# A change to a kernel

A Trainium2 kernel in raw Bass. Each change is traced through the code before it is run; then its result is given, and at the end why.

## The inputs

From the reference program:

~~~python
kernel_name = 'mk_decoder_postln_d2_seqx_r4_847a3f'
~~~

The reference program's inputs, by name, type and shape:

~~~text
x: float32 [16, 128, 512]
ctx_512: float32 [16, 128, 128]
L0_attn_wq: float32 [512, 512]
L0_attn_bq: float32 [512]
L0_attn_wk: float32 [128, 512]
L0_attn_bk: float32 [128]
L0_attn_wv: float32 [128, 512]
L0_attn_bv: float32 [128]
L0_attn_wo: float32 [512, 512]
L0_attn_bo: float32 [512]
L0_xattn_Wq: float32 [2048, 512]
L0_xattn_w_kc_q: float32 [16, 128, 384]
L0_xattn_w_kc_kv: float32 [16, 128, 128]
L0_xattn_W_qr: float32 [16, 384, 64]
L0_xattn_W_kr: float32 [16, 128, 64]
L0_xattn_Wo: float32 [512, 2048]
L0_ffn_w1: float32 [1408, 512]
L0_ffn_w2: float32 [1408, 512]
L0_ffn_w3: float32 [512, 1408]
L1_attn_Wqkv: float32 [512, 1536]
L1_attn_bqkv: float32 [1536]
L1_attn_Wout: float32 [512, 512]
L1_attn_bout: float32 [512]
L1_attn_slopes: float32 [16]
L1_xattn_Wq: float32 [512, 512]
L1_xattn_Wkv_expand: float32 [1024, 128]
L1_xattn_Wout: float32 [512, 512]
L1_ffn_gate_weight: float32 [8, 512]
L1_ffn_gate_up_weights: float32 [8, 704, 512]
L1_ffn_down_weights: float32 [8, 512, 352]
L1_ffn_shared_gate_up: float32 [1408, 512]
L1_ffn_shared_down: float32 [512, 704]
~~~

## The kernel

This version passes the check below. Parts that the changes do not touch are left out, as marked.

~~~python
import concourse.bass as bass
from concourse import mybir
from contextlib import ExitStack
F32 = mybir.dt.float32
F32R = mybir.dt.float32r
U32 = mybir.dt.uint32
ALU = mybir.AluOpType
ACT = mybir.ActivationFunctionType
AX = mybir.AxisListType.X
P = 128
B = 16
DM = 512
C = DM // P
GT = 4
G = B // GT
N = GT * P
H = 16
D = DM // H
KV = 4
XH = 16
XR = 64
XQ = 384
F0 = 1408
NF0 = F0 // P
E = 8
SN = P
MOST = B * P // SN
TILES = (2 * B * P - E) // SN + E
SLOTS = TILES * SN
F1 = 352
NE = E + 2
FT = [128, 128, 96]
EPS = 1e-5
# ... lines 34 to 36 left out
    def __init__(self, sb, i):
        self.six, self.mv = sb(f"six{i}", [P, 6]), sb(f"mv{i}", [P, 2])
        self.ve, self.rs, self.spare = sb(f"ve{i}", [P, 1]), sb(f"rs{i}", [P, 1]), sb(f"spare{i}", [P, 2])
class Transposer:
    def __init__(self, S, xth, xtl, sem, bank_of):
        self.S, self.xth, self.xtl, self.bank_of = S, xth, xtl, bank_of
        self.full, self.hi, self.lo = sem("xt_full"), sem("xt_hi"), sem("xt_lo")
    def on_pe(self, pe, t):
        S = self.S
        for c in range(C):
            m = pe.transpose(S.bank[self.bank_of(t)][:, c * P:(c + 1) * P], S.X[:, t, c * P:(c + 1) * P], S.ident[:, :])
        m.then_inc(self.full, 1)
    def on_act(self, act, t):
        act.wait_ge(self.full, t + 1)
        act.activation(self.xth[:, :, t * P:(t + 1) * P], four(self.S.bank[self.bank_of(t)]), ACT.Copy).then_inc(self.hi, 1)
    def on_dve(self, dve, t):
        dve.wait_ge(self.hi, t + 1)
        cols = slice(t * P, (t + 1) * P)
        dve.tensor_tensor(self.xtl[:, :, cols], four(self.S.bank[self.bank_of(t)]), f32(self.xth[:, :, cols]),
                          ALU.subtract).then_inc(self.lo, 1)
class Chain:
    def __init__(self, eng, sem):
        self.eng, self.sem, self.base, self.k = eng, sem, 0, 0
    def mark(self, ins):
        ins.then_inc(self.sem, 1)
        self.k += 1
        return self.base + self.k
    def link(self, ins):
        self.eng.wait_ge(self.sem, self.mark(ins))
    def wait(self, value):
        self.eng.wait_ge(self.sem, value)
    def turn(self, start, g, per):
        self.base, self.k = start + g * per, 0
def products(pe, out, wh, wl, xh, xl, first, last, **kw):
    pe.matmul(out, wh, xh, start=first, stop=False, **kw)
    pe.matmul(out, wh, xl, start=False, stop=False, **kw)
    return pe.matmul(out, wl, xh, start=False, stop=last, **kw)
class Ahead:
    def __init__(self, ctx, nc):
        words = DM + 3 * P + 3 * XR + P + DM
        sb = lambda n, shape, dt=F32: ctx.enter_context(nc.sbuf_tensor(f"ahead_{n}", shape, dt))
        self.krh, self.krl = sb("krh", [P, XH * XR], F32R), sb("krl", [P, XH * XR], F32R)
        self.kv = sb("kv", [P, B, P])
        self.folds = ExitStack()
        self.fold = [self.folds.enter_context(nc.sbuf_tensor(f"ahead_fold{i}", [P, words], F32)) for i in range(2)]
        self.kr = self.fold[1][:, 0:XH * XR]
class Late:
    def __init__(self, S, sb, sem, rows):
        self.S, self.rows = S, rows
        self.st = [Stats(sb, f"_late{i}") for i in range(len(rows))]
        self.ve, self.rs, self.chain, self.normed = sem("late_ve"), sem("late_rs"), sem("late_chain"), sem("late_normed")
    def on_dve_stats(self, dve):
        ch = Chain(dve, self.chain)
        for st, row in zip(self.st, self.rows):
            norm_stats(dve, ch, self.S.X[:, row, :], st, self.S).then_inc(self.ve, 1)
    def on_pool(self, pool):
        for k, st in enumerate(self.st):
            pool.wait_ge(self.ve, k + 1)
            pool.tensor_tensor(out=st.rs[:, :], in0=st.ve[:, :], in1=self.S.mhalf[:, :], op=ALU.pow).then_inc(self.rs, 1)
    def on_dve_normalize(self, dve):
        for k, (st, row) in enumerate(zip(self.st, self.rows)):
            dve.wait_ge(self.rs, k + 1)
            x = self.S.X[:, row, :]
            dve.tensor_scalar(x, x, st.mv[:, 0:1], st.rs[:, 0:1], ALU.subtract, ALU.mult).then_inc(self.normed, 1)
    def wait_row(self, eng, row):
        if row in self.rows:
            eng.wait_ge(self.normed, self.rows.index(row) + 1)
class Pair:
    def __init__(self, ctx, nc):
        sb = lambda n, shape, dt=F32: ctx.enter_context(nc.sbuf_tensor(f"pair_{n}", shape, dt))
        self.xgh, self.xgl = sb("xgh", [P, C, N], F32R), sb("xgl", [P, C, N], F32R)
        self.wqh, self.wql = sb("wqh", [P, C, DM], F32R), sb("wql", [P, C, DM], F32R)
        self.decay_kv = [sb(n, [P, C, DM], F32R) for n in ("wkh", "wkl", "wvh", "wvl")]
        first, second, third, fourth = self.decay_kv
        self.causal_kv = [first[:, i:i + 1, :] for i in range(C)]
        self.causal_o = (second, fourth)
        self.cgh, self.cgl = third[:, 0, :], third[:, 1, :]
        self.qt, self.kt = sb("qt", [P, 2, C, N]), sb("kt", [P, 2, C, N])
        self.v = sb("v", [P, 2, GT, H * D])
class Phase:
    def __init__(self, nc, name):
        self.nc, self.name, self.ctx, self.sems = nc, name, ExitStack(), []
    def __enter__(self):
        return self
    def sb(self, name, shape, dt=F32):
        return self.ctx.enter_context(self.nc.sbuf_tensor(f"{self.name}_{name}", shape, dt))
    def sem(self, name):
        self.sems.append(self.ctx.enter_context(self.nc.semaphore(f"{self.name}_{name}")))
        return self.sems[-1]
# ... lines 126 to 129 left out
                def _(sp):
                    for s in self.sems[0::5]:
                        sp.sem_clear(s)
                @block.scalar
                def _(act):
                    for s in self.sems[1::5]:
                        act.sem_clear(s)
                @block.vector
                def _(dve):
                    for s in self.sems[2::5]:
                        dve.sem_clear(s)
                @block.gpsimd
                def _(pool):
                    for s in self.sems[3::5]:
                        pool.sem_clear(s)
                @block.tensor
                def _(pe):
                    for s in self.sems[4::5]:
                        pe.sem_clear(s)
        self.ctx.__exit__(*exc)
def four(bank):
    return bank[:, :].rearrange("p (c n) -> p c n", n=P)
def f32(ap):
    return ap.bitcast(F32)
def norm_stats(dve, ch, row, st, S):
    dve.tensor_copy(st.spare[:, 0:1], S.mhalf[:, :])
    ch.link(dve.bn_stats(out=st.six[:, :], in_=row))
    dve.tensor_copy(st.spare[:, 1:2], S.mhalf[:, :])
    ch.link(dve.bn_aggr(out=st.mv[:, :], in_=st.six[:, :]))
    return dve.tensor_scalar(st.ve[:, :], st.mv[:, 1:2], EPS, None, ALU.add)
def attention_phase(nc, S, kind, w):
# ... lines 161 to 166 left out
    NPP = 2 if soft else 4
# ... lines 168 to 304 left out
        def bank_of(e):
            return S.bank[8 - NPP + place[e] % NPP]
        def wait_freed(eng, e):
            if e in act_frees:
                eng.wait_ge(free_a, act_frees[e])
            else:
                eng.wait_ge(free_d, dve_frees[e])
        def unit_banks(h):
            return S.psum[:, 2 * h:2 * h + 2, :].rearrange("p a (j n) -> p (a j) n", n=P)
        def tokens(b):
            return slice((b % GT) * P, (b % GT + 1) * P)
# ... lines 316 to 379 left out
            def bias_row(b, h):
                pool.wait_ge(pp_full, place[("x", b, h)] + 1)
                row = S.X[:, GT * b + h, :]
                pool.tensor_tensor(out=row, in0=row, in1=bor[:, :], op=ALU.add).then_inc(x_biased, 1)
# ... lines 384 to 409 left out
            def split(p):
                src, hi, lo = pieces[p]
                n = src.shape[1] * src.shape[2]
                if kind == "gqa" and p == 1:
                    act.wait_ge(ws_turned, C + 1)
                    act.activation(flat(hi), S.bank[4], ACT.Copy).then_inc(ws_hi, 1)
                else:
                    act.wait_ge(ws_in[p % 2], 16 * (p // 2 + p % 2))
                    act.activation(flat(hi), ws[p % 2][:, 0:n], ACT.Copy).then_inc(ws_hi, 1)
            def split_q():
                for c in range(C):
                    if kind == "gqa":
                        act.wait_ge(ws_turned, c + 1)
                        act.activation(wqh[:, c, :], S.bank[c], ACT.Copy).then_inc(wq_hi, 1)
                    else:
                        act.wait_ge(wq_in[c], 16)
                        act.activation(wqh[:, c, :], ws[0][:, c * DM:(c + 1) * DM], ACT.Copy).then_inc(wq_hi, 1)
# ... lines 427 to 441 left out
            def ternary_quarter(g):
                act.dma_start(tw[:, :, :, :], S.ternary[:, :, :, g * P:(g + 1) * P]).then_inc(tw_in, 16)
# ... lines 444 to 509 left out
            def split(p):
                src, hi, lo = pieces[p]
                n = src.shape[1] * src.shape[2]
                dve.wait_ge(ws_hi, p)
                if kind == "gqa" and p == 1:
                    whole = S.bank[4]
                else:
                    dve.wait_ge(ws_in[p % 2], 16 * (p // 2 + p % 2))
                    whole = ws[p % 2][:, 0:n]
                dve.tensor_tensor(flat(lo), whole, f32(flat(hi)), ALU.subtract).then_inc(ws_lo, 1)
            def constants():
                if kind == "decay":
                    dve.wait_ge(const_hi, 1)
                    upper16 = S.upper[:, :].unsqueeze(1).broadcast_to((P, H, P))
                    ch.link(dve.tensor_tensor(dec[:, :, :], dec[:, :, :], upper16, ALU.mult))
            def normalize(b):
                s = st[b % 2]
                row = S.X[:, b, :]
                dve.wait_ge(rs_done, b + 1)
                dve.tensor_scalar(row, row, s.mv[:, 0:1], s.rs[:, 0:1], ALU.subtract, ALU.mult).then_inc(x_normed, 1)
            def split_q():
                for c in range(C):
                    dve.wait_ge(wq_hi, c + 1)
                    if kind == "gqa":
                        whole = S.bank[c]
                    else:
                        dve.wait_ge(wq_in[c], 16)
                        whole = ws[0][:, c * DM:(c + 1) * DM]
                    dve.tensor_tensor(wql[:, c, :], whole, f32(wqh[:, c, :]), ALU.subtract).then_inc(wq_lo, 1)
                if n_loads:
                    dve.wait_ge(const_in, 16 * n_loads)
            def biases():
                ch.link(dve.tensor_tensor(bt[:, :], bqk[:, :], brp[:, 0, :], ALU.mult))
                ch.link(dve.tensor_tensor(bsw[:, :], bsw[:, :], brp[:, 1, :], ALU.mult))
                ch.link(dve.tensor_tensor(bqk[:, :], bsw[:, :], bt[:, :], ALU.add))
# ... lines 545 to 805 left out
def latent_phase(nc, S, w):
    T = XH // 2
    GB = 2
    NG = B // GB
    NT = GB * P
    CB = DM + 3 * P + 3 * XR + P + DM
    with Phase(nc, "latent") as phase:
# ... lines 813 to 891 left out
        BANKED = ("x", "c", "q", "k", "fm", "fc", "fv")
# ... lines 893 to 907 left out
        def wait_freed(eng, e):
            if e in act_frees:
                eng.wait_ge(free_a, act_frees[e])
            else:
                eng.wait_ge(free_d, dve_frees[e])
        def pair(i):
            return S.psum[:, 2 * i:2 * i + 2, :].rearrange("p a (j n) -> p (a j) n", n=P)
        def folded(s):
            out, at = [], 0
            for n in (DM, 3 * P, 3 * XR, P, DM):
                out.append(fold[s][:, at:at + n])
                at += n
            return out
        def half_dst(what, b, i):
            if what == "x":
                cols = slice(i * P, (i + 1) * P)
                return xgh[:, :, cols], xgl[:, :, cols]
            if what == "c":
                return kvh[:, :], kvl[:, :]
            if what == "fc":
                cols = slice(b * XR, (b + 1) * XR)
                return ch_[:, :, cols], cl_[:, :, cols]
            return vh[:, b, :], vl[:, XH - 1 - b, :]
        def half_src(what, bank):
            if what == "x":
                return four(bank)
            if what == "c":
                return bank[:, 0:NT]
            if what == "fc":
                return bank[:, 0:C * XR].rearrange("p (c r) -> p c r", r=XR)
            return bank
        def wait_half_free(eng, e):
            what, b, i = e
            if what == "x" and i == 0 and b:
                eng.wait_ge(pp_full, place[("q", b - 1, 3)] + 1)
            if what == "c" and b:
                eng.wait_ge(pp_full, place[("k", b - 1, 3)] + 1)
# ... lines 945 to 947 left out
        def _(sp):
            MID, LATE = DM, DM + 3 * P + 3 * XR
# ... lines 950 to 961 left out
        def _(pool):
            late.on_pool(pool)
            for k in range(B - 1):
                pool.wait_ge(ve_done, k + 1)
                pool.tensor_tensor(out=st[k % 2].rs[:, :], in0=st[k % 2].ve[:, :], in1=S.mhalf[:, :],
                                   op=ALU.pow).then_inc(rs_done, 1)
# ... lines 968 to 1007 left out
            def rotate(lo, hi):
                n = hi - lo
                rows, a1, a2 = kv[:, lo:hi, :], t1[:, 0:n, :], t2[:, 0:n, :]
                for s in range(2):
                    to, fro = (slice(k * (P // 2), (k + 1) * (P // 2)) for k in (s, 1 - s))
                    sn = kvr[:, 1, to].unsqueeze(1).broadcast_to((P, n, P // 2))
                    a = dve.tensor_tensor(a1[:, :, to], rows[:, :, fro], sn, ALU.mult)
                ch.link(a)
                ch.link(dve.tensor_tensor(a2, rows, kvr[:, 0, :].unsqueeze(1).broadcast_to((P, n, P)), ALU.mult))
                dve.tensor_tensor(rows, a1, a2, ALU.add).then_inc(kv_rot, 1)
            def normalize(k, b):
                s = st[k % 2]
                row = S.X[:, b, :]
                dve.wait_ge(rs_done, k + 1)
                dve.tensor_scalar(row, row, s.mv[:, 0:1], s.rs[:, 0:1], ALU.subtract, ALU.mult)
# ... lines 1023 to 1166 left out
def ternary_ffn_phase(nc, S, w):
    J = NF0
    with Phase(nc, "ternary") as phase:
        sb, sem = phase.sb, phase.sem
        xth, xtl = sb("xth", [P, C, B * P], F32R), sb("xtl", [P, C, B * P], F32R)
        RB = 3
# ... lines 1173 to 1192 left out
        def over_tokens(eng, body):
            body(0, True)
            with eng.Fori(1, G) as g:
                body(g, False)
        @block.sync
        def _(sp):
            for j in range(J):
                if j >= RB:
                    sp.wait_ge(quant, 3 * (j - RB + 1))
                sp.dma_start(raw[:, j % RB, :, :], S.ternary[:, j, :, :]).then_inc(raw_in[j % RB], 16)
# ... lines 1203 to 1242 left out
            dve.tensor_reduce(tot[:, :], S.tern_part[:, :].rearrange("p (g m) -> p m g", m=3), AX,
                              ALU.add).then_inc(summed, 1)
            dve.wait_ge(total, 1)
            for m in range(3):
                for s in range(2):
                    sign = 0.5 if s == 0 else -0.5
                    dve.tensor_scalar(thr[:, m, s:s + 1], yb[0][:, m:m + 1], sign / (F0 * DM), sign * 1e-8,
                                      ALU.mult, ALU.add).then_inc(thr_done, 1)
            dve.wait_ge(thr_done, 6)
            def compare(j):
                for m in range(3):
                    dve.wait_ge(below_done, 3 * j + m + 1)
                    dve.scalar_tensor_tensor(out=wq[:, j, m, :], in0=raw[:, j % RB, m, :], scalar=thr[:, m, 0:1],
                                             in1=below[:, m, :], op0=ALU.is_gt, op1=ALU.subtract).then_inc(quant, 1)
            for t in range(GT):
                xt.on_dve(dve, t)
            compare(0)
            def stats(g, i):
                norm_stats(dve, ch, S.X[:, g * GT + i, :], st[i], S).then_inc(ve_done, 1)
            def normalize(g, i):
                row = S.X[:, g * GT + i, :]
                dve.wait_ge(rs_done, g * GT + (i + 1))
                dve.tensor_scalar(row, row, st[i].mv[:, 0:1], st[i].rs[:, 0:1], ALU.subtract, ALU.mult)
            def body(g, first):
                if not first:
                    ch.turn(0, g - 1, 2 * GT)
                for j in range(J + 1):
                    if first and j < J:
                        for t in beside[j]:
                            xt.on_dve(dve, t)
                        if j == 0:
                            compare(1)
                    if j < J:
                        dve.wait_ge(sig_done, g * J + (j + 1))
                        dve.wait_ge(up_full, g * J + (j + 1))
                        if j >= 2:
                            dve.wait_ge(hh_done, g * J + (j - 1))
                        dve.tensor_tensor(hf[:, j % 2, :], sg[:, j % 2, :], up[j % 2][:, :], ALU.mult).then_inc(hf_done, 1)
                    if j >= 1:
                        q = (j - 1) % 2
                        dve.wait_ge(hh_done, g * J + j)
                        dve.tensor_tensor(hl[:, q, :], hf[:, q, :], f32(hh[:, q, :]), ALU.subtract).then_inc(hl_done, 1)
                    if first and j == 1:
                        late.on_dve_stats(dve)
                    if first and j == 3:
                        late.on_dve_normalize(dve)
                    if first and j + 2 < J:
                        compare(j + 2)
                    if not first and 1 <= j <= GT:
                        stats(g - 1, j - 1)
                    if not first and GT < j <= 2 * GT:
                        normalize(g - 1, j - GT - 1)
                for i in range(GT):
                    row = S.X[:, g * GT + i, :]
                    dve.wait_ge(down_done, g * (J * GT) + ((J - 1) * GT + i + 1))
                    dve.tensor_tensor(row, row, yb[i][:, :], ALU.add).then_inc(y_free, 1)
                dve.wait_ge(y_free, g * GT + GT)
            over_tokens(dve, body)
        @block.tensor
        def _(pe):
            pe.wait_ge(summed, 1)
            pe.matmul(yb[0][:, 0:3], S.ones_f[:, :], tot[:, :], start=True, stop=True).then_inc(total, 1)
            for t in range(GT):
                xt.on_pe(pe, t)
            pe.wait_ge(xt.lo, GT)
            pe.wait_ge(thr_done, 6)
            def body(g, first):
                toks = bass.ds(g * N, N)
                def ups(dst, m, j):
                    if first:
                        pe.wait_ge(quant, 3 * j + m + 1)
                    for c in range(C):
                        for n, x in enumerate((xth, xtl)):
                            a = pe.matmul(dst[:, :], wq[:, j, m, c * P:(c + 1) * P], x[:, c, toks],
                                          start=c == 0 and n == 0, stop=c == C - 1 and n == 1)
                    return a
                def down(j):
                    pe.wait_ge(hl_done, g * J + (j + 1))
                    if first:
                        pe.wait_ge(quant, 3 * j + 3)
                    for i in range(GT):
                        for n, h in enumerate((hh, hl)):
                            a = pe.matmul(yb[i][:, :], h[:, j % 2, i * P:(i + 1) * P], wq[:, j, 2, :],
                                          start=j == 0 and n == 0, stop=j == J - 1 and n == 1)
                        a.then_inc(down_done, 1)
                for j in range(J):
                    if j >= 2:
                        pe.wait_ge(sig_done, g * J + (j - 1))
                    ups(gate[j % 2], 0, j).then_inc(gate_full, 1)
                    if j >= 2:
                        pe.wait_ge(hf_done, g * J + (j - 1))
                    if first:
                        for t in beside[j]:
                            late.wait_row(pe, t)
                            xt.on_pe(pe, t)
                        if j == 2:
                            pe.wait_ge(xt.lo, 2 * GT)
                    if j >= 2:
                        down(j - 2)
                    if first and j >= 2 and beside[j]:
                        pe.wait_ge(xt.lo, beside[j][-1] + 1)
                    ups(up[j % 2], 1, j).then_inc(up_full, 1)
                down(J - 2)
                down(J - 1)
                if first:
                    pe.wait_ge(xt.lo, B)
            over_tokens(pe, body)
        blocks.close()
def shared_ffn_phase(nc, S, w):
    WE = 2 * F1 * C + len(FT) * DM
    J = 3
    Q = 2 * J
    EXTRA = DM // 2
    WIDE = [2 * J * P, 2 * (J - 1) * P + P]
    UP_AT, DOWN_AT = [0, EXTRA], [C * WIDE[0], EXTRA + C * WIDE[1]]
    CUT = [c * WIDE[0] for c in range(C + 1)] + [WE]
    CUT1 = [0, EXTRA] + [EXTRA + k * (WE - EXTRA) // 3 for k in range(1, 4)]
    A_DONE, B_DONE = len(CUT) - 1, len(CUT) + len(CUT1) - 2
    with Phase(nc, "shared") as phase:
        sb, sem = phase.sb, phase.sem
        xth = S.ring3[:, 0:C * B * P].rearrange("p (c n) -> p c n", c=C)
        xtl = sb("xtl", [P, C, B * P], F32R)
        raw, weh, wel = S.raw, S.weh, S.wel
        sg, hf = sb("sg", [P, 2, N]), sb("hf", [P, 2, N])
        hh, hl = sb("hh", [P, 2, N], F32R), sb("hl", [P, 2, N], F32R)
        gw = hf[:, 1, 0:C * D].rearrange("p (c e) -> p c e", c=C)
        lg, ex, m8, eq = (S.first_x[:, k * P:(k + 1) * P].rearrange("p (t e) -> p t e", e=E) for k in range(4))
        ix, ixf = sb("ix", [P, B, E], U32), sb("ixf", [P, B, E])
        given_ex = ixf
        low, high = sb("low", [P, B]), sb("high", [P, B])
        mx, rec = sb("mx", [P, B]), sb("rec", [P, B])
        route = sb("route", [P, MOST + E * E + TILES])
        scratch = sb("scratch", [P, 3, P])
        before, past = scratch[:, 0, :], scratch[:, :, :].rearrange("p a n -> p (a n)")[:, 0:TILES * E].rearrange("p (i e) -> p i e", e=E)
        given, slot = (scratch[:, k, :].rearrange("p (t e) -> p t e", e=E) for k in (1, 2))
        count, tiles, start, end = (sb(n, [P, E]) for n in ("count", "tiles", "start", "end"))
        pairs = sb("pairs", [P, E, MOST])
        posf, owner = sb("posf", [P, 2, B]), sb("owner", [P, TILES])
        turns = sb("turns", [P, 2, TILES])
        gate, up, yb = S.bank[0:2], S.bank[2:4], S.bank[4:8]
        raw_in, w_hi, w_lo = sem("raw_in"), sem("w_hi"), sem("w_lo")
        route_in, given_done, ranked = sem("route_in"), sem("given_done"), sem("ranked")
        slots_done, rows_done, scattered, scored = sem("slots_done"), sem("rows_done"), sem("scattered"), sem("scored")
        gw_in, gw_zero, first_x_in = sem("gw_in"), sem("gw_zero"), sem("first_x_in")
        rt_full, rt_copied, lg_full = sem("rt_full"), sem("rt_copied"), sem("lg_full")
        diff_done, ex_done, router_chain = sem("diff_done"), sem("ex_done"), sem("router_chain")
        gate_full, up_full, sig_done = sem("gate_full"), sem("up_full"), sem("sig_done")
        hf_done, hh_done, hl_done = sem("hf_done"), sem("hh_done"), sem("hl_done")
        down_done, y_free = sem("down_done"), sem("y_free")
        blocks = ExitStack()
        block = blocks.enter_context(nc.Block())
        xt = Transposer(S, xth, xtl, sem, lambda t: t % 7)
        def mixed(s, q):
            return s == 1 and q % J == J - 1
        def rows_of(s, q):
            return slice(P // 2, P) if mixed(s, q) else slice(0, P)
        def up_w(t, s, c, col):
            at = UP_AT[s] + c * WIDE[s] + col
            return t[:, s, at:at + P]
        def down_w(t, s, j):
            at = DOWN_AT[s] + j * DM
            if (s, j) == (0, J - 1):
                return [(0, t[:, 0, at:WE]), (EXTRA, t[:, 1, 0:EXTRA])]
            return [(0, t[rows_of(s, j), s, at:at + DM])]
        def ups_done(s, m, q):
            if s == 0:
                return m * Q + q + 1
            return m * 2 * (J - 1) + (2 * Q + (q // J) * (J - 1) + q % J + 1)
        def halves(eng, s):
            if s == 0:
                yield from range(G // 2)
            else:
                with eng.Fori(0, G // 2) as m:
                    yield m
        def over_experts(eng, body):
            for s in range(2):
                body(s, s == 1)
        @block.sync
        def _(sp):
            sp.dma_start(gw[:, :, :], w["router"]).then_inc(gw_in, 16)
            sp.dma_start(route[:, :], w["route"]).then_inc(route_in, 16)
            sp.dma_start(raw[:, :], w["experts"][E * P:(E + 1) * P, :]).then_inc(raw_in, 16)
            sp.wait_ge(w_lo, A_DONE)
            sp.dma_start(raw[:, :], w["experts"][(E + 1) * P:(E + 2) * P, :]).then_inc(raw_in, 16)
            sp.wait_ge(w_lo, B_DONE)
            sp.dma_start(raw[:, :], w["experts"][0:P, :]).then_inc(raw_in, 16)
            sp.wait_ge(scattered, 16 * 2 * B)
            sp.dma_start(S.first_x[:, :], S.x_slots[0:P, :]).then_inc(first_x_in, 16)
            sp.wait_ge(first_x_in, 16)
        @block.gpsimd
        def _(pool):
            pool.wait_ge(slots_done, 1)
            for t in range(B):
                for k in range(2):
                    at = bass.IndirectOffsetOnAxis(ap=S.pos[:, k * B + t:k * B + t + 1], axis=0)
                    pool.indirect_dma_start(S.x_slots, at, S.X[:, t, :], None).then_inc(scattered, 16)
                if t % GT == GT - 1:
                    pool.wait_ge(scattered, 16 * 2 * (t + 1))
            for n in range(2 * B):
                at = bass.IndirectOffsetOnAxis(ap=S.pos[:, n:n + 1], axis=0)
                pool.indirect_dma_start(S.s_slots, at, S.score[:, n:n + 1], None).then_inc(scored, 16)
            pool.wait_ge(scored, 16 * 2 * B)
        @block.scalar
        def _(act):
            for t in range(B):
                xt.on_act(act, t)
            act.wait_ge(raw_in, 16)
            for a, z in zip(CUT, CUT[1:]):
                act.activation(weh[:, 0, a:z], raw[:, a:z], ACT.Copy).then_inc(w_hi, 1)
            act.wait_ge(diff_done, 1)
            act.activation(ex[:, :, :], lg[:, :, :], ACT.Exp).then_inc(ex_done, 1)
            def body(s, last):
                if s == 1:
                    act.wait_ge(raw_in, 48)
                    act.wait_ge(gate_full, 2 * Q + 1)
                    act.activation(weh[:, 0, :], raw[:, :], ACT.Copy).then_inc(w_hi, 1)
                for m in halves(act, s):
                    t = m * Q
                    for q in range(Q + 1):
                        if q >= 1:
                            act.wait_ge(hf_done, t + (2 * Q * s + q))
                            if q >= 3:
                                act.wait_ge(down_done, t * GT + GT * (2 * Q * s + q - 2))
                            b, r = (q - 1) % 2, rows_of(s, q - 1)
                            act.activation(hh[r, b, :], hf[r, b, :], ACT.Copy).then_inc(hh_done, 1)
                        if q < Q:
                            act.wait_ge(gate_full, t + (2 * Q * s + q + 1))
                            if q >= 2:
                                act.wait_ge(hf_done, t + (2 * Q * s + q - 1))
                            n = P // 2 if mixed(s, q) else P
                            act.activation(sg[rows_of(s, q), q % 2, :], gate[q % 2][0:n, :], ACT.Silu).then_inc(sig_done, 1)
                        k = q - 2
                        if s == 0 and m == 0 and 0 <= k < len(CUT1) - 1:
                            act.wait_ge(raw_in, 32)
                            act.activation(weh[:, 1, CUT1[k]:CUT1[k + 1]], raw[:, CUT1[k]:CUT1[k + 1]], ACT.Copy).then_inc(w_hi, 1)
            over_experts(act, body)
        @block.vector
        def _(dve):
            rc = Chain(dve, router_chain)
            dve.memset(scratch[:, 0, :], 0.0).then_inc(gw_zero, 1)
            for t in range(B):
                xt.on_dve(dve, t)
            def low_part(s, cuts, k, done):
                dve.wait_ge(w_hi, done + k + 1)
                a, z = cuts[k], cuts[k + 1]
                dve.tensor_tensor(wel[:, s, a:z], raw[:, a:z], f32(weh[:, s, a:z]), ALU.subtract).then_inc(w_lo, 1)
            for k in range(2):
                low_part(0, CUT, k, 0)
            dve.wait_ge(rt_full, 1)
            dve.tensor_copy(sg[:, 0, :], yb[3]).then_inc(rt_copied, 1)
            for k in range(2, C):
                low_part(0, CUT, k, 0)
            dve.wait_ge(lg_full, 1)
            b8 = lambda t: t.unsqueeze(2).broadcast_to((P, B, E))
            by_tile = yb[2].rearrange("p (i g e) -> p g i e", i=GT, e=D)[:, :, :, 0:E]
            rc.link(dve.tensor_copy(lg[:, :, :].rearrange("p (g i) e -> p g i e", i=GT), by_tile))
            rc.link(dve.tensor_reduce(mx[:, :], lg[:, :, :], AX, ALU.max))
            dve.tensor_tensor(lg[:, :, :], lg[:, :, :], b8(mx[:, :]), ALU.subtract).then_inc(diff_done, 1)
            dve.wait_ge(ex_done, 1)
            rc.link(dve.tensor_reduce(mx[:, :], ex[:, :, :], AX, ALU.add))
            rc.link(dve.reciprocal(rec[:, :], mx[:, :]))
            rc.link(dve.tensor_tensor(ex[:, :, :], ex[:, :, :], b8(rec[:, :]), ALU.mult))
            for t in range(B):
                a = dve.max(out=m8[:, t, :], in_=ex[:, t, :])
            rc.link(a)
            for t in range(B):
                a = dve.max_index(ix[:, t, :], m8[:, t, :], ex[:, t, :])
            rc.link(a)
            rc.link(dve.tensor_copy(ixf[:, :, :], ix[:, :, :]))
            io = S.iota[:, :].unsqueeze(1).broadcast_to((P, B, E))
            for dst, op in ((low, ALU.min), (high, ALU.max)):
                a = dve.tensor_tensor(dst[:, :], ixf[:, :, 0], ixf[:, :, 1], op)
            rc.link(a)
            for dst, first in ((eq, low), (lg, high)):
                a = dve.tensor_tensor(dst[:, :, :], io, b8(first[:, :]), ALU.is_equal)
            rc.link(a)
            dve.tensor_scalar(before[:, :], S.dist[:, :], 0.0, None, ALU.is_gt)
            rc.link(dve.tensor_tensor(given[:, :, :], eq[:, :, :], lg[:, :, :], ALU.add))
            dve.tensor_reduce(count[:, :], given[:, :, :].rearrange("p t e -> p e t"), AX, ALU.add).then_inc(given_done, 1)
            weighed = (m8, given_ex)
            for dst, own in zip(weighed, (eq, lg)):
                a = dve.tensor_tensor(dst[:, :, :], ex[:, :, :], own[:, :, :], ALU.mult)
            rc.link(a)
            for k, dst in enumerate(weighed):
                dve.tensor_reduce(S.score[:, k * B:(k + 1) * B], dst[:, :, :], AX, ALU.add)
            low_part(0, CUT, C, 0)
            def positions():
                dve.wait_ge(route_in, 16)
                steps = route[:, 0:MOST].unsqueeze(1).broadcast_to((P, E, MOST))
                earlier = route[:, MOST:MOST + E * E].rearrange("p (a b) -> p a b", b=E)
                dve.wait_ge(ranked, 1)
                rc.link(dve.tensor_copy(end[:, :], yb[1][:, 0:E]))
                rc.link(dve.tensor_tensor(pairs[:, :, :], end[:, :].unsqueeze(2).broadcast_to((P, E, MOST)), steps, ALU.is_gt))
                rc.link(dve.tensor_reduce(tiles[:, :], pairs[:, :, :], AX, ALU.add))
                rc.link(dve.tensor_tensor(pairs[:, :, 0:E], earlier, tiles[:, :].unsqueeze(1).broadcast_to((P, E, E)), ALU.mult))
                rc.link(dve.tensor_reduce(start[:, :], pairs[:, :, 0:E], AX, ALU.add))
                rc.link(dve.tensor_scalar(start[:, E - 1:E], tiles[:, E - 1:E], -1.0, float(TILES), ALU.mult, ALU.add))
                rc.link(dve.scalar_tensor_tensor(out=slot[:, :, :], in0=start[:, :].unsqueeze(1).broadcast_to((P, B, E)),
                                                 scalar=float(SN), in1=yb[0][:, 0:B * E].rearrange("p (t e) -> p t e", e=E),
                                                 op0=ALU.mult, op1=ALU.add))
                for k, own in ((0, eq), (1, lg)):
                    a = dve.tensor_tensor(own[:, :, :], own[:, :, :], slot[:, :, :], ALU.mult)
                rc.link(a)
                for k, own in ((0, eq), (1, lg)):
                    a = dve.tensor_reduce(posf[:, k, :], own[:, :, :], AX, ALU.add)
                rc.link(a)
                dve.tensor_copy(S.pos[:, :], posf[:, :, :].rearrange("p k t -> p (k t)")).then_inc(slots_done, 1)
            def owners():
                rc.link(dve.tensor_tensor(end[:, :], start[:, :], tiles[:, :], ALU.add))
                tile_ids = route[:, MOST + E * E:MOST + E * E + TILES]
                rc.link(dve.tensor_tensor(past[:, :, :], tile_ids.unsqueeze(2).broadcast_to((P, TILES, E)),
                                          end[:, :].unsqueeze(1).broadcast_to((P, TILES, E)), ALU.is_ge))
                rc.link(dve.tensor_reduce(owner[:, :], past[:, :, :], AX, ALU.add))
                rc.link(dve.tensor_scalar(owner[:, :], owner[:, :], E - 1.0, None, ALU.min))
                for k in range(2):
                    a = dve.tensor_scalar(turns[:, k, :], owner[:, :], 3.0 * k + 3.0, -3.0, ALU.is_ge, ALU.mult)
                rc.link(a)
                rc.link(dve.tensor_tensor(turns[:, 0, :], turns[:, 0, :], turns[:, 1, :], ALU.add))
                dve.tensor_tensor(S.ring[:, :], owner[:, :], turns[:, 0, :], ALU.add).then_inc(rows_done, 1)
                dve.tensor_scalar(S.owner1[:, :], owner[:, :], 1.0, None, ALU.add).then_inc(rows_done, 1)
                dve.tensor_scalar(S.free_at[:, :], end[:, :], 1.0, None, ALU.add).then_inc(rows_done, 1)
                dve.tensor_scalar(S.landed_at[:, :], end[:, :], 1.0, None, ALU.add).then_inc(rows_done, 1)
                dve.wait_ge(rows_done, 4)
            def body(s, last):
                if s == 1:
                    low_part(0, [0, WE], 0, B_DONE)
                for m in halves(dve, s):
                    t = m * Q
                    def sums(gg):
                        if s == 0:
                            dve.wait_ge(scattered, m * (2 * 16 * 2 * GT) + (gg + 1) * 16 * 2 * GT)
                        for i in range(GT):
                            row = S.X[:, bass.ds(m * (2 * GT) + (gg * GT + i), 1), :].rearrange("p a n -> p (a n)")
                            dve.wait_ge(down_done, t * GT + GT * (2 * Q * s) + (gg * J * GT + (J - 1) * GT + i + 1))
                            dve.tensor_tensor(row, row, yb[i][:, :], ALU.add).then_inc(y_free, 1)
                    for q in range(Q + 1):
                        if q >= 1:
                            b, r = (q - 1) % 2, rows_of(s, q - 1)
                            dve.wait_ge(hh_done, t + (2 * Q * s + q))
                            dve.tensor_tensor(hl[r, b, :], hf[r, b, :], f32(hh[r, b, :]), ALU.subtract).then_inc(hl_done, 1)
                        if s == 0 and m == 0 and q == 2:
                            positions()
                        if q == J + 1:
                            sums(0)
                        if q < Q:
                            r = rows_of(s, q)
                            dve.wait_ge(sig_done, t + (2 * Q * s + q + 1))
                            if mixed(s, q):
                                dve.wait_ge(gate_full, t + (2 * Q * s + q + 1))
                            else:
                                dve.wait_ge(up_full, ups_done(s, m, q))
                            if q >= 2:
                                dve.wait_ge(hh_done, t + (2 * Q * s + q - 1))
                            risen = (gate if mixed(s, q) else up)[q % 2]
                            dve.tensor_tensor(hf[r, q % 2, :], sg[r, q % 2, :], risen[r, :], ALU.mult).then_inc(hf_done, 1)
                        if s == 0 and m == 0 and q == 3:
                            owners()
                        if s == 0 and m == 0 and 2 <= q < len(CUT1) + 1:
                            low_part(1, CUT1, q - 2, A_DONE)
                        if q == Q:
                            sums(1)
            over_experts(dve, body)
        @block.tensor
        def _(pe):
            def logits(groups):
                for c in range(C):
                    for k, half in enumerate((xth, xtl)):
                        for g in groups:
                            m = pe.matmul(yb[3][D * g:D * g + D, :], gw[:, c, :], f32(half[:, c, g * N:(g + 1) * N]),
                                          start=False, stop=False)
            def router_rows():
                pe.wait_ge(rt_copied, 1)
                for i in range(GT):
                    m = pe.transpose(yb[2][:, i * P:(i + 1) * P], sg[:, 0, i * P:(i + 1) * P], S.ident[:, :])
                m.then_inc(lg_full, 1)
            for t in range(B):
                if t >= 7:
                    pe.wait_ge(xt.lo, t - 6)
                xt.on_pe(pe, t)
            pe.wait_ge(gw_in, 16)
            pe.wait_ge(gw_zero, 1)
            pe.matmul(yb[3], scratch[:, 0, :], S.ident[:, 0:1].broadcast_to((P, N)), start=True, stop=False)
            pe.wait_ge(xt.lo, B)
            logits(range(G))
            pe.matmul(yb[3][:, 0:1], scratch[:, 0, :], S.ident[:, 0:1], start=False, stop=True).then_inc(rt_full, 1)
            def ranks():
                pe.wait_ge(given_done, 1)
                pe.matmul(yb[0][:, 0:B * E], before[:, :], given[:, :, :].rearrange("p t e -> p (t e)"), start=True, stop=False)
                for t in range(B - 1):
                    n = B - 1 - t
                    pe.matmul(yb[0][:, (t + 1) * E:B * E].rearrange("p (t e) -> p t e", e=E), S.ones_f[:, :],
                              given[:, t:t + 1, :].broadcast_to((P, n, E)), start=False, stop=t == B - 2)
                pe.matmul(yb[1][:, 0:E], S.ones_f[:, :], count[:, :], start=True, stop=True).then_inc(ranked, 1)
            def ups(dst, s, col, toks, first=False):
                for c in range(C):
                    if first:
                        pe.wait_ge(w_lo, c + 1)
                    m = products(pe, dst, up_w(weh, s, c, col), up_w(wel, s, c, col),
                                 xth[:, c, toks], xtl[:, c, toks], c == 0, c == C - 1)
                return m
            def body(s, last):
# ... lines 1644 to 1687 left out
def expert_ffn_phase(nc, S, w):
    WU, WD = 2 * F1 * C, len(FT) * DM
    WE = WU + WD
    J = len(FT)
    HW = J * P
    PIECES = [slice(i * WE // 3, (i + 1) * WE // 3) for i in range(3)]
    NX = 4
# ... lines 1695 to 1725 left out
        def rows(t, i):
            return t[i * P:(i + 1) * P, :]
# ... lines 1728 to 1731 left out
            def load(i):
                sp.dma_start(xin[:, i % NX, :], rows(S.x_slots, i)).then_inc(x_in[i % NX], 16)
            def load_score(i):
                sp.dma_start(sc[:, i % NX:i % NX + 1], rows(S.s_slots, i)).then_inc(s_in[i % NX], 16)
# ... lines 1736 to 1779 left out
            def landed(e):
                at = pool.value_load(S.landed_at[0:1, e:e + 1], min_val=1, max_val=TILES)
                pool.wait_ge(y_copied, at)
                pool.tensor_tensor(out=spare[:, e - E + 6:e - E + 7], in0=spare[:, 0:1], in1=spare[:, 0:1], op=ALU.add)
            def slots(n):
                return bass.IndirectOffsetOnAxis(ap=S.pos[:, n:n + 1], axis=0)
            def norm(k):
                lo, hi = sets[k]
                pool.wait_ge(ve_done, k + 1)
                pool.tensor_tensor(out=rs[:, lo:hi], in0=ve[:, lo:hi], in1=S.mhalf[:, :].broadcast_to((P, hi - lo)),
                                   op=ALU.pow).then_inc(rs_done, 1)
# ... lines 1791 to 1803 left out
            def tokens(i):
                act.wait_ge(tr_full, i + 1)
                if i >= 2:
                    act.wait_ge(up_full, i - 1)
                act.activation(xgh[:, i % 2, :, :], four(tr), ACT.Copy).then_inc(tr_hi, 1)
            def store(i):
                act.wait_ge(tile_done, i + 2)
                if i >= 1:
                    act.wait_ge(y_out[(i - 1) % 2], 16 * ((i - 1) // 2 + 1))
                act.wait_ge(s_in[i % NX], 16 * (i // NX + 1))
                act.activation(ys[:, i % 2, :], yb[i % 2], ACT.Copy, scale=sc[:, i % NX:i % NX + 1]).then_inc(y_copied, 1)
# ... lines 1815 to 1836 left out
            def tokens(i):
                dve.wait_ge(tr_hi, i + 1)
                if i >= 2:
                    dve.wait_ge(up_full, i - 1)
                dve.tensor_tensor(xgl[:, i % 2, :, :], four(tr), f32(xgh[:, i % 2, :, :]), ALU.subtract).then_inc(tr_lo, 1)
# ... lines 1842 to 1854 left out
            def spread(k):
                lo, hi = sets[k]
                dve.wait_ge(mv_done, hi)
                dve.tensor_scalar(ve[:, lo:hi], mv[:, lo:hi, 1], EPS, None, ALU.add).then_inc(ve_done, 1)
            def shifts(k):
                lo, hi = sets[k]
                dve.wait_ge(rs_done, k + 1)
                dve.scalar_tensor_tensor(out=shift[:, lo:hi], in0=mv[:, lo:hi, 0], scalar=-1.0, in1=rs[:, lo:hi],
                                         op0=ALU.mult, op1=ALU.mult).then_inc(shift_done, 1)
# ... lines 1864 to 1884 left out
            def owner(i):
                ring = pe.value_load(S.ring[0:1, i:i + 1], min_val=0, max_val=2)
                order = pe.value_load(S.owner1[0:1, i:i + 1], min_val=1, max_val=E)
                return ring, order
            def transposes(i):
                if i:
                    pe.wait_ge(x_in[i % NX], 16 * (i // NX + (i % NX > 0)))
                    pe.wait_ge(tr_lo, i)
                x = xin[:, i % NX, :] if i else S.first_x
                for c in range(C):
                    m = pe.transpose(tr[:, c * P:(c + 1) * P], x[:, c * P:(c + 1) * P], S.ident[:, :])
                m.then_inc(tr_full, 1)
            def moving(t, ring, lo, n, r=P):
                return t[0:r, bass.ds(ring, 1), lo:lo + n].rearrange("p a n -> p (a n)")
            def ups(dst, i, ring, col):
                for c in range(C):
                    at = c * 2 * F1 + col
                    m = products(pe, dst[:, 0:F1], xgh[:, i % 2, c, :], xgl[:, i % 2, c, :],
                                 moving(weh, ring, at, F1), moving(wel, ring, at, F1), c == 0, c == C - 1)
                return m
            def down(i, ring):
                pe.wait_ge(ht_lo, i + 1)
                if i >= 2:
                    pe.wait_ge(y_copied, i - 1)
                for j in range(J):
                    r, cols = FT[j], slice(j * P, (j + 1) * P)
                    m = products(pe, yb[i % 2], hth[0:r, i % 2, cols], htl[0:r, i % 2, cols],
                                 moving(weh, ring, WU + j * DM, DM, r), moving(wel, ring, WU + j * DM, DM, r),
                                 j == 0, j == J - 1)
                m.then_inc(tile_done, 1)
# ... lines 1915 to 1939 left out
def build(nc, a, out, phases=6):
    with ExitStack() as ctx:
        S = Shared()
        def sb(n, shape, dt=F32):
            return ctx.enter_context(nc.sbuf_tensor(n, shape, dt))
        S.psum = ctx.enter_context(nc.psum_tensor("banks", [P, 8, N], F32))
# ... lines 1946 to 1955 left out
        S.x_slots, S.y_slots = (nc.dram_tensor(n, (SLOTS, DM), F32).ap() for n in ("x_slots", "y_slots"))
        S.pos, S.free_at = sb("pos", [P, 2 * B], U32), sb("free_at", [P, E], U32)
        S.landed_at = sb("landed_at", [P, E], U32)
        S.s_slots = nc.dram_tensor("s_slots", (SLOTS, 1), F32).ap()
# ... lines 1960 to 1965 left out
        S.tril, S.upper, S.causal = (masks.enter_context(nc.sbuf_tensor(n, [P, P], F32)) for n in ("tril", "upper", "causal"))
        loaded, S.ones_set = ctx.enter_context(nc.semaphore("tables_in")), ctx.enter_context(nc.semaphore("ones_set"))
        S.x0_in = [ctx.enter_context(nc.semaphore(f"x0_in{i}")) for i in range(GT)]
        S.fold_in = [ctx.enter_context(nc.semaphore(f"fold_in{i}")) for i in range(2)]
        S.loaded, S.ident_in, S.kv_in = loaded, ctx.enter_context(nc.semaphore("ident_in")), ctx.enter_context(nc.semaphore("kv_in"))
# ... lines 1971 to 1975 left out
            def _(sp):
                for i in range(GT):
                    sp.dma_start(S.X[:, i, :], S.x_dram[:, i, :]).then_inc(S.x0_in[i], 16)
            @block.scalar
            def _(act):
                act.dma_start(S.ident[:, :], a[""]["ident"]).then_inc(S.ident_in, 16)
                act.wait_ge(S.ones_set, 2)
                act.activation(S.warm[:, :], S.mhalf[:, :], ACT.Exp).then_inc(S.ones_set, 1)
            @block.vector
            def _(dve):
                for t, v in ((S.ones_f[:, :], 1.0), (S.mhalf[:, :], -0.5)):
                    dve.memset(t, v).then_inc(S.ones_set, 1)
                dve.wait_ge(S.ones_set, 2)
# ... lines 1989 to 2002 left out
        if phases >= 6:
            pair.close()
            masks.close()
            WE = 2 * F1 * C + len(FT) * DM
# ... lines 2007 to 2013 left out
        else:
            with nc.Block() as block:
                dbg = ctx.enter_context(nc.semaphore("dbg"))
                @block.sync
                def _(sp):
                    sp.dma_start(S.out_dram, S.X[:, :, :]).then_inc(dbg, 16)
                    sp.wait_ge(dbg, 16)
def layouts(i):
    import numpy as np
    def lay(t):
        return np.ascontiguousarray(t.reshape(-1, P, t.shape[1]).transpose(1, 0, 2))
    def rows(t):
        return np.ascontiguousarray(np.broadcast_to(t.reshape(1, -1), (P, t.size)))
    def cols(*ts):
        t = np.concatenate([t.reshape(-1, P) for t in ts]).T
        return np.ascontiguousarray(np.concatenate([t, np.zeros((P, 8 - t.shape[1]), t.dtype)], 1))
# ... lines 2030 to 2070 left out
def tables():
# ... lines 2072 to 2075 left out
    def rope(pos, inv, repeat):
        fr = pos[:, None].astype(f) * inv[None, :]
        e = np.repeat(fr, 2, -1) if repeat else np.concatenate([fr, fr], -1)
        sn = np.sin(e)
        sn[:, :e.shape[1] // 2] *= -1
        return np.stack([np.cos(e), sn])
# ... lines 2082 to 2092 left out
    route = np.tile(np.concatenate([np.arange(MOST) * SN, earlier.reshape(-1), np.arange(TILES)]), (P, 1))
    o = {"expert.route": route, "ident": np.eye(P), "tril": np.where(d >= 0, 1.0, 0.0), "upper": np.where(d <= 0, 1.0, 0.0),
         "causal": np.where(d >= 0, 0.0, -1e38), "dist": np.maximum(-d, 0), "iota": np.tile(np.arange(E), (P, 1)),
# ... lines 2096 to 2098 left out
def kernel(**inputs):
# ... lines 2100 to 2105 left out
    for name, v in arrays.items():
        group, _, key = name.rpartition(".")
        a[group][key] = nc.dram_tensor("in_" + name.replace(".", "_"), v.shape, F32, kind="ExternalInput").ap()
    out = nc.dram_tensor("out", (B, P, DM), F32, kind="ExternalOutput").ap()
# ... lines 2110 to 2113 left out
~~~

## The check

Each version is built for the chip and then run in the instruction-level simulator with its race detector on. The run must end, and the outputs must be finite and agree with the reference within bounds. A version can fail by a data race, a semaphore race, a deadlock, NaN or inf, wrong values, a read of memory that it has not written, or a refusal by the build. The simulator fills memory that was never written with NaN and refuses most reads of bytes that still belong to an earlier tile.

## Change 1, to the kernel above

~~~diff
--- before.py
+++ after.py
@@ -1440,6 +1440,8 @@
                     pool.wait_ge(scattered, 16 * 2 * (t + 1))
             for n in range(2 * B):
                 at = bass.IndirectOffsetOnAxis(ap=S.pos[:, n:n + 1], axis=0)
+                if n and n % 2 == 0:
+                    pool.wait_ge(scored, 16 * n)
                 pool.indirect_dma_start(S.s_slots, at, S.score[:, n:n + 1], None).then_inc(scored, 16)
             pool.wait_ge(scored, 16 * 2 * B)
         @block.scalar
~~~

### Trace

1. The diff has one hunk, in `shared_ffn_phase`, gpsimd block, second loop (`for n in range(2 * B)`). It adds `pool.wait_ge(scored, 16 * n)` for even n from 2 to 30, between the construction of `at` and the `pool.indirect_dma_start(S.s_slots, at, S.score[:, n:n + 1], None).then_inc(scored, 16)`. It touches semaphore `scored` and the issue time of the DMAs that read `S.score` and `S.pos` and write `S.s_slots`. No buffer, bank, shape or index changes.

2. Counts for the first trips. B = 16, so n runs 0..31. n = 0: `if n` is false, DMA 0 is issued. n = 1: 1 % 2 is 1, DMA 1 is issued. n = 2: wait for `scored >= 32`; two DMAs were issued, each adding 16, total 32. The value is reached exactly when both have ended. n = 3: no wait. n = 4: wait for 64, four DMAs issued, total 64.

3. Middle and last. n = 16: wait for 256, with DMAs 0..15 issued, 16 × 16 = 256. n = 30: wait for 480, with 30 DMAs issued, 480. n = 31: no wait. The closing line `pool.wait_ge(scored, 16 * 2 * B)` asks for 512, and 32 × 16 = 512. No value exceeds what has been issued before it on the same queue.

4. Can different increments meet one of these waits? The Trainium skill's DMA page says that a wait on a semaphore shared by DMAs in flight can pass early when a later DMA's engine completions fill the count. At the wait before n, only DMAs 0..n-1 have been issued, since the later ones stand behind the wait in the pool's program order. The threshold equals the full sum 16n, so every engine of every earlier DMA has posted. No subset can reach it.

5. Does `scored` start at 0 and does anything else touch it? It is made by `sem("scored")` in this phase. In the printed lines of the phase only these DMAs increment it and only pool waits on it. The clear sits in the phase's exit, whose head is left out; its printed part clears after the body's blocks. Pool reaches its last wait at 512 before leaving its block, so no increment of `scored` is outstanding after that.

6. Is a cycle possible through the slower pool? The new waits depend only on pool's own already issued DMAs, which need nothing from another engine once issued. Engines waiting on pool's work use `scattered`: sp with `16 * 2 * B` = 512, and dve in `sums` with `m * 256 + (gg + 1) * 128`. All 32 scattering DMAs are issued and waited for before the changed loop, at t = 15 with 512. The new waits delay none of them.

7. Do the operands stay valid while the score DMAs are delayed? `S.pos` is written once in the printed part of this phase, by the `dve.tensor_copy(S.pos[:, :], ...)` that increments `slots_done`; pool starts with `pool.wait_ge(slots_done, 1)`. `S.score` is written by two `tensor_reduce` instructions over columns 0..15 and 16..31, ahead of `positions()` on dve. The chain of `rc.link` calls in `positions()` waits for later dve instructions to end, and `slots_done` comes after them. Later dve work, `owners()`, writes `S.ring`, `S.owner1`, `S.free_at` and `S.landed_at`, not these two. Delay adds no overlapping write.

8. Does the delay expose `S.s_slots`? Its reads are in `load_score` of `expert_ffn_phase`, a later phase. The final wait for 512 still stands before pool leaves the block. The score DMAs write rows chosen by distinct positions for each (token, choice) pair, and the added waits only order some of them further. Rows, columns and offsets are as before.

9. Is the instruction legal where it stands? `pool.wait_ge` on a constant is already used in this block, with values up to 512; 480 is below that. `n` is a Python integer in an unrolled loop, so the `if` is settled at build. `at` is a description object, and a wait after it changes nothing. The neighbours are DMAs whose semaphore updates fire on completion.

10. Weighing. No fault was found. The riskiest new access is the wait at `16 * n` on a semaphore shared by two DMAs in flight. It is closed by the threshold being the total of all issued increments, with `then_inc(scored, 16)` of DMA n behind the wait. The change should only lengthen pool's tail, and the version is expected to pass.

Verdict before the run: it passes the check (chance of passing: 97 in 100).

### Result

The version passed the check. It also gave the right result on a Trainium2 chip.

## Why change 1 passed

A near version failed with a semaphore race:

~~~text
SemaphoreRace: Pool (I-14918) waits for semaphore $165 shared_scored >= 16, which can be met by Pool (I-14912) (incremented it to 16) and also by Pool (I-14915) (incremented it to 32): on hardware the wait may pass after either.
~~~

From that version to this one:

~~~diff
--- before.py
+++ after.py
@@ -1441,6 +1441,6 @@
             for n in range(2 * B):
                 at = bass.IndirectOffsetOnAxis(ap=S.pos[:, n:n + 1], axis=0)
-                if n >= 2:
-                    pool.wait_ge(scored, 16 * (n - 1))
+                if n and n % 2 == 0:
+                    pool.wait_ge(scored, 16 * n)
                 pool.indirect_dma_start(S.s_slots, at, S.score[:, n:n + 1], None).then_inc(scored, 16)
             pool.wait_ge(scored, 16 * 2 * B)
~~~

The easiest place to break is a wait on `scored`, because up to two DMAs that increment it are in flight together. `if n and n % 2 == 0: pool.wait_ge(scored, 16 * n)` asks for the whole sum of what Pool has issued: at n = 2 two DMAs and 32, at n = 16 sixteen and 256, at n = 30 thirty and 480. DMA n stands behind the wait, so only the completion of every earlier DMA meets it.

The near version waited for `16 * (n - 1)`. At n = 2 it asked for 16 while DMAs 0 and 1 were both issued. The message says just that: `shared_scored >= 16` "can be met by Pool (I-14912) (incremented it to 16) and also by Pool (I-14915) (incremented it to 32)". These two are likely DMAs 0 and 1.

The deciding rule is in the message, and the Trainium skill's DMA page agrees: DMAs finish independently, and with two in flight on one semaphore a partial sum does not say which has landed. The final `pool.wait_ge(scored, 16 * 2 * B)` asks for 512, the total of 32 DMAs, and is safe for the same reason.

The trace in hindsight. The forecast was right. Step 4 decided it: the threshold equals the full sum 16n, so no subset of increments can reach it; steps 2 and 3 supply the counts 32, 256, 480 and 512, which recount correctly. Step 5 rested in part on the exit code whose head is left out, and step 8 took the distinct positions and the single later reader as given, with the rest of the expert phase left out. The result settles both doubts for this version in the simulator, and the chip run gave the right values. The near version on a chip: not run.

To carry over. When a wait is added between DMAs of one queue that share one semaphore, and only these DMAs increment it, compare its threshold with the sum of all increments issued before it on that queue: the full sum is safe, while a smaller one that counts only one of two DMAs in flight, neither ordered after the other, can be met by either.
